# A change to a kernel

A Trainium2 kernel in raw Bass. Each change is traced through the code before it is run; then its result is given, and at the end why.

## The inputs

From the reference program:

~~~python
kernel_name = 'mk_gnn_preln_d1_gnn_r8_5a9f36'
_drawn_inputs = setup_inputs
def setup_inputs(seed: int=0):
    np.random.seed(seed)
    _w = jnp.asarray
    def _rec_inputs():
        import jax
        import jax.numpy as jnp
        _gk = jax.random.key(seed)
        x = -0.000202 + 1 * jax.random.normal(jax.random.fold_in(_gk, 1), (6250, 64), jnp.float32)
        src = jax.random.randint(jax.random.fold_in(_gk, 2), (200000,), 0, 6250, jnp.int32)
        dst = jax.random.randint(jax.random.fold_in(_gk, 3), (200000,), 0, 6250, jnp.int32)
        _o = jnp.argsort(dst, stable=True)
        src = src[_o]
        dst = dst[_o]
        return (x, src, dst)
    x, src, dst = _rec_inputs()
    def _L0_gnn_setup():
        import jax, jax.numpy as jnp
        import numpy as np
        N_NODES = 12500
        N_EDGES = 200000
        D = 64
        def _ngcf_conv(x, W1, W2, src, dst, n_nodes):
            ones = jnp.ones(src.shape[0], dtype=x.dtype)
            deg_out = jnp.clip(jax.ops.segment_sum(ones, src, num_segments=n_nodes), 1.0)
            deg_in = jnp.clip(jax.ops.segment_sum(ones, dst, num_segments=n_nodes), 1.0)
            norm = jax.lax.rsqrt(deg_out[src] * deg_in[dst])
            h_src = x[src]
            h_dst = x[dst]
            msg = (h_src @ W1 + h_src * h_dst @ W2) * norm[:, None]
            agg = jax.ops.segment_sum(msg, dst, num_segments=n_nodes)
            return x @ W1 + agg
        key = jax.random.key(seed)
        ks = jax.random.split(key, 8)
        s = 1.0 / np.sqrt(D)
        return {'x': jax.random.normal(ks[0], (N_NODES, D), dtype=jnp.float32), 'edge_src': jax.random.randint(ks[1], (N_EDGES,), 0, N_NODES, dtype=jnp.int32), 'edge_dst': jax.random.randint(ks[2], (N_EDGES,), 0, N_NODES, dtype=jnp.int32), 'W1_1': jax.random.normal(ks[3], (D, D), dtype=jnp.float32) * s, 'W2_1': jax.random.normal(ks[4], (D, D), dtype=jnp.float32) * s, 'W1_2': jax.random.normal(ks[5], (D, D), dtype=jnp.float32) * s, 'W2_2': jax.random.normal(ks[6], (D, D), dtype=jnp.float32) * s}
    _L0_gnn_all = _L0_gnn_setup()
    _L0_gnn_in = {k: v for k, v in _L0_gnn_all.items() if k in ('W1_1', 'W2_1', 'W1_2', 'W2_2')}
    del _L0_gnn_all
    return {'x': x, 'src': src, 'dst': dst, 'L0_gnn_W1_1': _L0_gnn_in['W1_1'], 'L0_gnn_W2_1': _L0_gnn_in['W2_1'], 'L0_gnn_W1_2': _L0_gnn_in['W1_2'], 'L0_gnn_W2_2': _L0_gnn_in['W2_2']}
def setup_inputs(seed=0):
    import zlib
    import numpy as np
    out = dict(_drawn_inputs(seed))
    spreads = {}
    factors = {}
    for name, (base, spread) in spreads.items():
        noise = np.random.default_rng([zlib.crc32(name.encode()), seed]).standard_normal(out[name].shape)
        drawn = base * np.exp(spread * noise) if base else spread * noise
        out[name] = jnp.asarray(drawn.astype(out[name].dtype))
    for name, factor in factors.items():
        out[name] = (out[name] * factor).astype(out[name].dtype)
    return out
~~~

## The kernel

This version passes the check below. Parts that the changes do not touch are left out, as marked.

~~~python
from contextlib import ExitStack
import concourse.bass as bass
from concourse import mybir
from concourse.alu_op_type import AluOpType as ALU
FP32 = mybir.dt.float32
# ... lines 6 to 11 stand in the diff
U16 = mybir.dt.uint16
ACT = mybir.ActivationFunctionType
AX = mybir.AxisListType
NODES, D, EDGES = 6250, 64, 200000
P, Q = 125, 50
BLOCKS = 49
WORDS = 16
PERWORD = 8
GROUPS = BLOCKS * WORDS
TILES, ROWS = 7, 112
PER_TILE = BLOCKS // TILES
SPAN = 384
STEPS = SPAN // 128
BSTEPS = WORDS * STEPS
GRAIN = 16
ROWLEN = 1600
# ... lines 28 to 43 stand in the diff
KEYLEN = GROUPS * STEPS * 2
STACKLEN = 2 * PER_TILE * SPAN
MID = 24
# ... lines 47 to 51 left out
class Chain:
    def __init__(self, eng, sem):
        self.eng, self.sem, self.n = eng, sem, 0
    def __call__(self, ins):
        self.n += 1
        ins.then_inc(self.sem, 1)
# ... lines 58 to 61 left out
def node_rows(dram, s, b0, b1):
    rows = 32
    if b1 == BLOCKS and b0 == BLOCKS - 1:
        rows = len(range(128 * b0 + s, NODES, 4))
# ... lines 66 to 76 left out
def fast_path(nc, c, x, src, dst, weights, out, flag):
    def sb(name, shape, dt):
        return c.enter_context(nc.sbuf_tensor(name, shape, dt))
    def ps(name, shape, dt=FP32):
        return c.enter_context(nc.psum_tensor(name, shape, dt))
    def sem(name):
        return c.enter_context(nc.semaphore(name))
    stab = nc.dram_tensor("samples", [SROWS, SAMPLES], I32, kind="Internal").ap()
    src_rows = src.rearrange("(r e) -> r e", e=GRAIN)
    dst_rows = dst.rearrange("(r e) -> r e", e=GRAIN)
    dst_main = dst.rearrange("(p c) -> p c", p=SROWS)
    words = sb("words", [128, BLOCKS, Q, WORDS], U16)
# ... lines 89 to 108 stand in the diff
    group0 = sb("group0", [ROWS, TILES], FP32)
    offset = sb("offset", [ROWS, TILES], FP32)
    before = sb("before", [ROWS, TILES], FP32)
    begin = sb("begin", [ROWS, TILES], FP32)
    begin_i = sb("begin_i", [ROWS, TILES], U32)
    ident = sb("ident", [128, 128], FP32)
    identb = sb("identb", [128, 128], BF16)
# ... lines 116 to 126 stand in the diff
    rstd = sb("rstd", [128, BLOCKS], FP32)
    bound = sb("bound", [128, 1], FP32)
# ... lines 129 to 142 left out
    fine = []
# ... lines 144 to 148 left out
    los_flat = los[:].rearrange("p a s c -> p (a s c)")
    los_1, los_2 = los_flat[:, BSTEPS * 128:2 * BSTEPS * 128], los_flat[:, 2 * BSTEPS * 128:]
    dst_i = los_2[0:SROWS, 0:2 * ROWLEN].bitcast(I32)
    later = los_2[0:SROWS, 2 * ROWLEN:2 * ROWLEN + GROUPS]
    first = los_2[0:SROWS, 2 * ROWLEN + GROUPS:2 * ROWLEN + 3 * GROUPS].bitcast(FP32)
    window = los_1[0:ROWS, 0:2 * TILES * SAMPLES].bitcast(I32).rearrange("p (t e) -> p t e", t=TILES)
# ... lines 155 to 175 stand in the diff
    g1 = [work_f[:, (4 + i) * D:(5 + i) * D] for i in range(2)]
    pair = [work_f[:, (6 + 2 * i) * D:(8 + 2 * i) * D].rearrange("p (k f) -> p k f", k=2) for i in range(2)]
    pair_t = [work_f[:, (10 + 2 * i) * D:(12 + 2 * i) * D] for i in range(2)]
    slab = [ps(f"slab{i}", [128, 512]) for i in range(2)]
# ... lines 180 to 182 left out
    bound_ps = turn_t[:, 3 * 128:3 * 128 + D]
# ... lines 184 to 191 left out
    consts = sem("consts")
# ... lines 193 to 196 left out
    x_in = sem("x_in")
    later_ready = sem("later_ready")
    rows_counted = sem("rows_counted")
    row_ready = sem("row_ready")
    window_in = [sem(f"window_in{i}") for i in range(2)]
# ... lines 202 to 233 stand in the diff
    hi0_ready = sem("hi0_ready")
    parts0_ready = sem("parts0_ready")
# ... lines 236 to 249 left out
    totals_ready = sem("totals_ready")
    totals_summed = sem("totals_summed")
# ... lines 252 to 266 stand in the diff
    def pairs_of(u):
        return (STEPS * (u + 1) + 1) // 2
    def pairs_beside(u):
        first = 3 * (u // 2) + 4
        return [m for m in ((first, first + 1) if u % 2 == 0 else (first + 2,)) if m < UNITS * STEPS // 2]
    with nc.Block() as block:
        @block.sync
        def _(sp):
            def load_x():
                sp.wait_ge(x_zeroed, 1)
                for s in range(4):
                    for b0, b1 in ((0, BLOCKS - 1), (BLOCKS - 1, BLOCKS)):
                        part, n = node_rows(x, s, b0, b1)
                        sp.dma_start(x_sb[32 * s:32 * s + n, b0:b1], part).then_inc(x_in, 16)
# ... lines 281 to 299 left out
            for b0, b1 in STORES:
                sp.wait_ge(y_ready, b1)
                for s in range(4):
                    part, n = node_rows(out, s, b0, b1)
                    sp.dma_start(part, x_sb[32 * s:32 * s + n, b0:b1]).then_inc(y_out, 16)
# ... lines 305 to 307 left out
        def _(pool):
            nc.gpsimd.iota(first, [[PERWORD, GROUPS]], base=0, channel_multiplier=0,
                           allow_small_or_imprecise_dtypes=True).then_inc(consts, 1)
            nc.gpsimd.iota(group0[:], [[PERWORD * ROWS, TILES]], base=0, channel_multiplier=PERWORD,
                           allow_small_or_imprecise_dtypes=True).then_inc(consts, 1)
            nc.gpsimd.iota(iota_p[:], [[1, 4], [4, 32]], base=0, channel_multiplier=0,
                           allow_small_or_imprecise_dtypes=True).then_inc(consts, 1)
            nc.gpsimd.iota(of_v[:, 1], [[1, Q - 1]], base=-MID, channel_multiplier=0,
                           allow_small_or_imprecise_dtypes=True).then_inc(consts, 1)
            nc.gpsimd.iota(part_i[:], [[0, 1]], base=0, channel_multiplier=1).then_inc(consts, 1)
            nc.gpsimd.iota(word_no[:], [[1, WORDS]], base=0, channel_multiplier=0,
                           allow_small_or_imprecise_dtypes=True).then_inc(consts, 1)
            nc.gpsimd.memset(identb[:], 0.0).then_inc(consts, 1)
            nc.gpsimd.memset(ident[:], 0.0).then_inc(consts, 1)
# ... lines 322 to 330 stand in the diff
                nc.gpsimd.indirect_dma_start(
                    out=window[:, t, :], out_offset=None, in_=stab,
                    in_offset=bass.IndirectOffsetOnAxis(ap=row_i[:, t:t + 1], axis=0)).then_inc(
                        window_in[min(t, 1)], 16)
            def fetch(t, k):
# ... lines 336 to 358 stand in the diff
                fetch(0, k)
            for t in range(1, TILES):
                find_window(t)
# ... lines 362 to 388 stand in the diff
            v(nc.vector.tensor_copy(iota_pairs, iota_p[:].bitcast(FP32)))
            v(nc.vector.tensor_scalar(part_i[:], part_i[:], 31, None, ALU.bitwise_and))
# ... lines 391 to 396 left out
            nc.vector.tensor_tensor(out=select[:].rearrange("p (w v) -> p w v", w=WORDS),
                                    in0=of_v[:, 2].unsqueeze(1).to_broadcast([96, WORDS, Q - 1]),
                                    in1=mask[:].unsqueeze(2).to_broadcast([96, WORDS, Q - 1]),
                                    op=ALU.mult).then_inc(select_ready, 1)
            dve.wait_ge(dst_in, 32)
# ... lines 402 to 408 stand in the diff
            def find_begin(t0, t1):
                dve.wait_ge(window_in[min(t0, 1)], 16 * (t1 - t0))
                for t in range(t0, t1):
                    v(nc.vector.tensor_scalar(junk[:, t], window[:, t], group0[:, t:t + 1], None,
                                              ALU.is_lt, ALU.add, accum_out=before[:, t:t + 1]))
                v(nc.vector.scalar_tensor_tensor(begin[:, t0:t1], row_f[:, t0:t1], float(SAMPLES), before[:, t0:t1],
# ... lines 415 to 484 stand in the diff
                v(nc.vector.tensor_scalar(scale1[:].bitcast(I32), power[:].bitcast(I32), -1.0, float(254 << 23),
                                          ALU.mult, ALU.add))
                v(nc.vector.tensor_scalar(scale1[:], scale1[:], 2.0 ** 14, None, ALU.mult))
                v(nc.vector.tensor_scalar(unscale1[:], power[:], 2.0 ** -14 / UNIT, None, ALU.mult))
            def unpack(n):
# ... lines 490 to 493 left out
                for s in range(4):
                    to = tile_words[:, n % 2, :, 8 * s:8 * s + 8]
                    if s == 0:
                        ins = nc.vector.tensor_scalar(to, packed, 0x03030303, None, ALU.bitwise_and)
                    else:
                        ins = nc.vector.tensor_scalar(to, packed, 2 * s, 0x03030303, ALU.logical_shift_right,
# ... lines 500 to 539 stand in the diff
                                        in1=rdo_sc0[:, qs].unsqueeze(2).to_broadcast([128, PIECE, D]),
                                        op=ALU.mult).then_inc(scaled_ready, 1)
            def low_piece(i):
                qs = slice(i * PIECE, (i + 1) * PIECE)
                dve.wait_ge(hi0_ready, i + 1)
                nc.vector.tensor_tensor(out=parts0[:, qs, D:2 * D], in0=scaled[:, qs], in1=parts0[:, qs, 0:D],
                                        op=ALU.subtract).then_inc(parts0_ready, 1)
# ... lines 547 to 553 left out
            def sums(n):
# ... lines 555 to 561 left out
                nc.vector.scalar_tensor_tensor(s_sum[a], acc[a][:, D:2 * D], unscale, s_hi[a],
                                               ALU.mult, ALU.add).then_inc(s_ready, 1)
# ... lines 564 to 590 left out
            for n in range(POSITIONS + 1):
                if n > 0:
                    finish(n - 1)
                if n == BLOCKS:
                    dve.wait_ge(root_ready, BLOCKS)
                    nc.vector.tensor_reduce(out=totals[:, 1:2], in_=deg_in[:], axis=AX.X,
                                            op=ALU.add).then_inc(totals_ready, 1)
# ... lines 598 to 608 left out
        def _(pe):
            pe.wait_ge(later_ready, 1)
            for t in range(TILES):
                ins = nc.tensor.matmul(row_ps[0:ROWS, t:t + 1], later[:, t * ROWS:(t + 1) * ROWS], onesb[0:SROWS],
                                       start=True, stop=True)
            ins.then_inc(rows_counted, 1)
            def turn(t):
# ... lines 616 to 621 stand in the diff
                ins.then_inc(turned, 1)
            def weigh_hots(m):
                if m >= 2:
                    pe.wait_ge(weights_ready, m - 1)
                for bank, (u, k) in enumerate(slots(m)):
                    i, t, j = u % 2, u // UPT, u // 2 % PER_TILE
                    if i == 0 and k == 0:
                        pe.wait_ge(stack_in[t % 2][j], 48 * (t // 2 + 1))
                    ins = nc.tensor.matmul(diff[m % 2][:, bank, 0:HALF],
                                           stack[0:80, t % 2, j, k * 128:(k + 1) * 128],
                                           select[0:80, i * HALF:(i + 1) * HALF], start=True, stop=True)
                ins.then_inc(diff_ready, 1)
            def products(u):
                for m in pairs_beside(u):
# ... lines 636 to 654 stand in the diff
                weigh_hots(m)
            for u in range(UNITS):
# ... lines 657 to 663 stand in the diff
            pe.wait_ge(slab_saved, UNITS)
# ... lines 665 to 671 left out
            def weigh(n):
                a = n % 2
                pe.wait_ge(t_saved, n + 1)
                if n >= 2:
                    if n - 2 < BLOCKS:
                        pe.wait_ge(z_used, n - 1)
                    else:
                        pe.wait_ge(y_ready, n - 1 - BLOCKS)
                        pe.wait_ge(z_used, BLOCKS)
                nc.tensor.matmul(turn_z[a][:, 0:D], pair_t[a], wt[:, n // BLOCKS], start=True,
                                 stop=True).then_inc(z_ready, 1)
            for n in range(POSITIONS):
# ... lines 684 to 690 left out
                for q in range(BLOCKS):
                    if n == 0 and q % PIECE == 0:
                        pe.wait_ge(parts0_ready, q // PIECE + 1)
                    if n == BLOCKS and q == BLOCKS - 1:
                        pe.wait_ge(parts1_ready, BLOCKS)
                    ins = nc.tensor.matmul(acc[a][:, 0:width], tiles[:, a, q], parts[:, q, 0:width],
# ... lines 697 to 705 left out
                ins.then_inc(acc_ready, 1)
            turn_pair(POSITIONS - 1)
            weigh(POSITIONS - 1)
# ... lines 709 to 723 stand in the diff
                nc.scalar.activation(to, turn_t[:, 0:STEPS * ROWS].rearrange("e (j i) -> e j i", j=STEPS)
                                     .unsqueeze(3).to_broadcast([128, STEPS, ROWS, 2]), ACT.Copy).then_inc(keys_ready, 1)
            def save_weights(m):
                act.wait_ge(diff_ready, m + 1)
# ... lines 728 to 749 stand in the diff
                for m in pairs_beside(u):
                    save_weights(m)
                if u in SAVE_AFTER:
# ... lines 753 to 761 stand in the diff
            act.wait_ge(deg_ready, 1)
            nc.scalar.activation(rdo[:], rdo[:], ACT.Sqrt).then_inc(deg_rooted, 1)
            for i in range(BLOCKS // PIECE):
                qs = slice(i * PIECE, (i + 1) * PIECE)
                act.wait_ge(scaled_ready, i + 1)
                nc.scalar.activation(parts0[:, qs, 0:D], scaled[:, qs], ACT.Copy).then_inc(hi0_ready, 1)
            def save_t(n):
# ... lines 769 to 771 left out
                nc.scalar.activation(pair_t[n % 2], t_ps[n % 2][:, 0:128], ACT.Copy).then_inc(t_saved, 1)
            for n in range(POSITIONS + 1):
                if n:
                    save_t(n - 1)
                    if n - 1 < BLOCKS:
                        act.wait_ge(g1_ready, n)
                        nc.scalar.activation(parts1[:, n - 1, 0:D], g1[(n - 1) % 2], ACT.Copy).then_inc(hi1_ready, 1)
                        nc.scalar.activation(h[:, n - 1], turn_z[(n - 1) % 2][:, 0:D], ACT.Relu,
                                             scale=rdi[:, n - 1:n]).then_inc(z_used, 1)
# ... lines 781 to 791 left out
def general_start(nc, c, x, src, dst, weights, out):
    kit = Kit()
    def sb(name, shape, dt, c=c):
        return c.enter_context(nc.sbuf_tensor(name, shape, dt))
    def ps(name, shape, c=c, dt=FP32):
        return c.enter_context(nc.psum_tensor(name, shape, dt))
    def sem(name, c=c):
        return c.enter_context(nc.semaphore(name))
    kit.sb, kit.ps, kit.sem = sb, ps, sem
# ... lines 801 to 811 left out
    with ExitStack() as c1:
        sq = sb("e_sq", [P, Q, D], FP32, c1)
        mean = sb("e_mean", [P, Q], FP32, c1)
        var = sb("e_var", [P, Q], FP32, c1)
        loaded = sem("e_loaded", c1)
        steps = sem("e_steps", c1)
        squared = sem("e_squared", c1)
        var_ready = sem("e_var_ready", c1)
        std_ready = sem("e_std_ready", c1)
# ... lines 821 to 861 left out
def general_path(nc, kit):
    x_v, out_v, src, dst = kit.x_v, kit.out_v, kit.src, kit.dst
    sb, ps, sem, tally = kit.sb, kit.ps, kit.sem, kit.tally
    ident, ones, wt, h, rdo, rdi = kit.ident, kit.ones, kit.wt, kit.h, kit.rdo, kit.rdi
    TILES = EDGES // P
    gtab = nc.dram_tensor("g_table", [NODES, D], FP32, kind="Internal").ap()
    stab = nc.dram_tensor("s_table", [NODES + P, D], FP32, kind="Internal").ap()
    with ExitStack() as c:
# ... lines 870 to 884 left out
        rows = sb("e_rows", [P, D], FP32, c)
# ... lines 886 to 906 left out
        def scatter(name, to, gather):
            with ExitStack() as c1:
# ... lines 909 to 916 left out
                added = sem(name + "added", c1)
# ... lines 918 to 993 left out
        turned = sem("e_turned", c)
# ... lines 995 to 998 left out
        h_ready = sem("e_h_ready", c)
        for n, (to, r) in enumerate(((src, rdo), (dst, rdi))):
# ... lines 1001 to 1092 left out
~~~

## The check

Each version is built for the chip and then run in the instruction-level simulator with its race detector on. The run must end, and the outputs must be finite and agree with the reference within bounds. A version can fail by a data race, a semaphore race, a deadlock, NaN or inf, wrong values, a read of memory that it has not written, or a refusal by the build. The simulator fills memory that was never written with NaN and refuses most reads of bytes that still belong to an earlier tile.

## Change 1, to the kernel above

~~~diff
--- before.py
+++ after.py
@@ -6,6 +6,7 @@
 BF16 = mybir.dt.bfloat16
 FP16 = mybir.dt.float16
 FP8 = mybir.dt.float8e4
+FP8E5 = mybir.dt.float8e5
 I32 = mybir.dt.int32
 U32 = mybir.dt.uint32
 I16 = mybir.dt.int16
@@ -28,16 +29,20 @@
 SROWS = EDGES // ROWLEN
 SAMPLES = ROWLEN // GRAIN
 LASTBEGIN = (EDGES - SPAN) // GRAIN
-QW = 50
-LOS_RING = 6
+LOS_RING = 3
 HOT_RING = 4
+SAVED_RING = 3
 EARLY_TILES = 4
 EPS = 1e-5
 UNIT = 2.0 ** -9
+EDGE_UNIT = 2.0 ** -13
+BOTH = 1.0 + 0x3C / 1024.0
+MAGIC = 2.0 ** 23
 SC0 = 2.0 ** 12
 PITCH = 130
 PIECE = 7
 HALF = 8 * (Q - 1)
+COLS = HALF + Q - 1
 UNITS = 2 * BLOCKS
 USTEPS = BSTEPS // 2
 UPT = 2 * PER_TILE
@@ -89,20 +94,20 @@
     x_sb = sb("x_sb", [128, BLOCKS, D], FP32)
     h = sb("h", [128, BLOCKS, D], FP32)
     late = sb("late", [128, BLOCKS * PITCH], FP16)
-    los = sb("los", [128, LOS_RING, USTEPS, 128], BF16)
-    hots = sb("hots", [128, HOT_RING, 2, USTEPS, QW], BF16)
+    los = sb("los", [128, LOS_RING, BSTEPS, 128], BF16)
+    hots = sb("hots", [128, HOT_RING, USTEPS, Q - 1], FP16)
+    saved = sb("saved", [128, SAVED_RING, COLS], FP32)
     mixed = sb("mixed", [128, KEYLEN + STACKLEN], BF16)
     work = sb("work", [128, 4 * SPAN], I32)
     p_rows = sb("p_rows_sb", [ROWS, SPAN], BF16)
-    q_rows = sb("q_rows", [ROWS, 2, SPAN], FP16)
+    q_rows = sb("q_rows", [ROWS, SPAN], FP16)
     rows = sb("rows", [ROWS, 3, SPAN], FP16)
     select = sb("select", [96, WORDS * (Q - 1)], FP16)
     part_i = sb("part_i", [96, 1], I32)
     part_f = sb("part_f", [96, 1], FP32)
     word_no = sb("word_no", [96, WORDS], FP32)
     mask = sb("mask", [96, WORDS], FP32)
-    minus_mid = sb("minus_mid", [128, 1], FP32)
-    hist = sb("hist", [128, Q - 1], FP32)
+    hist = sb("hist", [128, Q - 1], I32)
     last = sb("last", [SROWS, 1], FP32)
     row_f = sb("row_f", [ROWS, TILES], FP32)
     row_i = sb("row_i", [ROWS, TILES], U32)
@@ -116,11 +121,10 @@
     iota_p = sb("iota_p", [128, 128], BF16)
     onesb = sb("onesb", [128, 1], BF16)
     ones = sb("ones", [128, 1], FP32)
-    sixteens = sb("sixteens", [128, 128], BF16)
-    bias = sb("bias", [128, HALF], BF16)
     wt = sb("wt", [128, 2, D], FP32)
     eps = sb("eps", [128, 1], FP32)
-    row_sum = sb("row_sum", [128, BLOCKS], FP32)
+    stats = sb("stats", [128, BLOCKS, 6], FP32)
+    spread = sb("spread", [128, 2, BLOCKS], FP32)
     neg_mean = sb("neg_mean", [128, BLOCKS], FP32)
     var = sb("var", [128, BLOCKS], FP32)
     std = sb("std", [128, BLOCKS], FP32)
@@ -155,21 +159,18 @@
     samples = los_1[0:SROWS, 2 * TILES * SAMPLES:2 * (TILES + 1) * SAMPLES].bitcast(I32)
     junk = los_1[0:ROWS, 2 * (TILES + 1) * SAMPLES:(3 * TILES + 2) * SAMPLES].rearrange("p (t e) -> p t e", t=TILES)
     words_late = flat_words[:, (BLOCKS - 3) * Q * WORDS:].bitcast(FP32)
-    squares = words_late[:, 0:PIECE * D].rearrange("p (q f) -> p q f", f=D)
     wabs = words_late[:, 448:512]
     norms = words_late[:, 512:640]
     of_v = words_late[0:96, 640:640 + 3 * (Q - 1)].rearrange("p (k v) -> p k v", k=3)
     parts0 = los_flat[:, 0:BLOCKS * PITCH].bitcast(FP16).rearrange("p (q c) -> p q c", c=PITCH)
-    scaled = (hots[:].rearrange("p a k s c -> p (a k s c)")[:, 0:2 * BLOCKS * D].bitcast(FP32)
-              .rearrange("p (q f) -> p q f", f=D))
+    scaled = los_flat[:, 128 * 64:128 * 64 + 2 * BLOCKS * D].bitcast(FP32).rearrange("p (q f) -> p q f", f=D)
     keys = mixed[:, 0:KEYLEN].rearrange("p (s t) -> p s t", t=2)
     stack = mixed[:, KEYLEN:KEYLEN + STACKLEN].bitcast(FP16).rearrange("p (a j e) -> p a j e", a=2, j=PER_TILE)
     tiles = mixed[:, 0:Q * 128].bitcast(FP8).rearrange("p (a q c) -> p a q c", a=2, c=128)
     tile_words = mixed[:, 0:Q * 128].bitcast(I32).rearrange("p (a q c) -> p a q c", a=2, c=32)
-    p_i = work[0:ROWS, 0:SPAN]
-    q_i = work[0:ROWS, SPAN:2 * SPAN]
+    q_i = work[0:ROWS, 0:SPAN]
+    p_i = work[0:ROWS, SPAN:2 * SPAN]
     place = work[0:ROWS, 2 * SPAN:3 * SPAN].bitcast(FP32)
-    inside = work[0:ROWS, 3 * SPAN:4 * SPAN].bitcast(FP32)
     work_f = work[:].bitcast(FP32)
     s_hi = [work_f[:, i * D:(i + 1) * D] for i in range(2)]
     s_sum = [work_f[:, (2 + i) * D:(3 + i) * D] for i in range(2)]
@@ -202,32 +203,33 @@
     begin_ready = sem("begin_ready")
     fine_in = [sem(f"fine_in{t}") for t in range(TILES)]
     low_bits = sem("low_bits")
-    q_bits = sem("q_bits")
     p_saved = sem("p_saved")
-    q_saved = sem("q_saved")
+    place_ready = sem("place_ready")
+    exact_ready = sem("exact_ready")
     rows_ready = sem("rows_ready")
     stack_zeroed = sem("stack_zeroed")
     stack_in = [[sem(f"stack_in{a}_{j}") for j in range(PER_TILE)] for a in range(2)]
     select_ready = sem("select_ready")
     diff_ready = sem("diff_ready")
     weights_ready = sem("weights_ready")
+    words_copied = sem("words_copied")
     hist_added = sem("hist_added")
-    pads_zeroed = sem("pads_zeroed")
     turned = sem("turned")
     keys_ready = sem("keys_ready")
     los_ready = sem("los_ready")
-    hots_ready = sem("hots_ready")
     slab_ready = sem("slab_ready")
     slab_saved = sem("slab_saved")
     dve_steps = sem("dve_steps")
     act_steps = sem("act_steps")
     wabs_ready = sem("wabs_ready")
     bound_ready = sem("bound_ready")
+    bound_read = sem("bound_read")
     var_ready = sem("var_ready")
     std_ready = sem("std_ready")
+    rstd_ready = sem("rstd_ready")
     pool_steps = sem("pool_steps")
-    summed = sem("summed")
-    squared = sem("squared")
+    stats_ready = sem("stats_ready")
+    h_ready = sem("h_ready")
     deg_ready = sem("deg_ready")
     deg_rooted = sem("deg_rooted")
     scaled_ready = sem("scaled_ready")
@@ -252,15 +254,17 @@
     y_ready = sem("y_ready")
     y_out = sem("y_out")
     POSITIONS = 2 * BLOCKS
-    DECODE_AFTER = [{UPT * t + 4 + 2 * part: t + 1 for t in range(TILES - 1)} for part in range(3)]
-    SAVE_AFTER = {UPT * t + 4: t + 1 for t in range(TILES - 1)}
-    TURN_AFTER = {UPT * t + 6: t + 1 for t in range(TILES - 1)}
-    KEYS_AFTER = {UPT * t + 7: t + 1 for t in range(TILES - 1)}
+    BEGIN = [max(0, UPT * t - 4) for t in range(TILES - 1)]
+    DECODE = {u0 + after: (t + 1, step) for t, u0 in enumerate(BEGIN) for step, after in enumerate((0, 1, 2, 3, 4, 8, 9))}
+    WEIGH_BESIDE = {u0 // 2 + 4: t + 1 for t, u0 in enumerate(BEGIN)}
+    SAVE_AFTER = {u0 + 4: t + 1 for t, u0 in enumerate(BEGIN)}
+    TURN_AFTER = {u0 + 6: t + 1 for t, u0 in enumerate(BEGIN)}
+    KEYS_AFTER = {u0 + 7: t + 1 for t, u0 in enumerate(BEGIN)}
     FETCH_AFTER = {4 + 2 * (t - 2) + k: (t, k) for t in range(2, TILES) for k in range(2)}
-    FIRST_SCALE, BOUND, SECOND_SCALE = 10, 12, 16
-    NORM_SUM, NORM_CENTRE, NORM_VAR, NORM_STD, NORM_RSTD, NORM_OUT = 18, 22, 27, 42, 45, 47
-    def hist_lag(u):
-        return max(2, 5 - u // UPT)
+    FIRST_SCALE, BOUND, SECOND_SCALE = 5, 12, 8
+    STATS, PER_BLOCK = 6, 4
+    NORM = {u: n for n, u in enumerate(u for u in range(38, UNITS) if u not in DECODE)}
+    STD_AFTER = 55
     STORES = ((0, 16), (16, 32), (32, 42), (42, 48), (48, 49))
     def slots(m):
         return [((2 * m + i) // STEPS, (2 * m + i) % STEPS) for i in range(2)]
@@ -322,9 +326,8 @@
             pool.wait_ge(consts, 8)
             nc.gpsimd.affine_select(out=identb[:], in_=identb[:], compare_op=ALU.not_equal, fill=1.0,
                                     base=0, pattern=[[-1, 128]], channel_multiplier=1).then_inc(consts, 1)
-            nc.gpsimd.memset(sixteens[:], 256.0).then_inc(consts, 1)
-            nc.gpsimd.memset(bias[:, 0:HALF], 256.0).then_inc(consts, 1)
-            nc.gpsimd.memset(minus_mid[:], -float(MID)).then_inc(consts, 1)
+            nc.gpsimd.memset(hist[:].bitcast(FP32), float(2 ** 21)).then_inc(hist_added, 1)
+            nc.gpsimd.memset(words[:, :, Q - 1:Q, :], 0).then_inc(consts, 1)
             pool.wait_ge(row_ready, 1)
             pool.wait_ge(samples_out, 32)
             def find_window(t):
@@ -336,23 +339,67 @@
                 nc.gpsimd.indirect_dma_start(
                     out=fine[t][:, k], out_offset=None, in_=(src_rows, dst_rows)[k],
                     in_offset=bass.IndirectOffsetOnAxis(ap=begin_i[:, t:t + 1], axis=0)).then_inc(fine_in[t], 16)
-            def ones_of(u):
-                pool.wait_ge(weights_ready, pairs_of(u))
-                nc.gpsimd.tensor_scalar(hots[:, u % HOT_RING, 1], hots[:, u % HOT_RING, 0], 1.0, None,
-                                        ALU.min).then_inc(hots_ready, 1)
+            def keep_words(u):
+                pool.wait_ge(slab_saved, u + 1)
+                pool.wait_ge(hist_added, u + 1)
+                nc.gpsimd.tensor_tensor(out=hist[:], in0=hist[:], in1=saved[:, u % SAVED_RING, 0:Q - 1].bitcast(I32),
+                                        op=ALU.add).then_inc(hist_added, 1)
+                low = saved[:, u % SAVED_RING, Q - 1:COLS].bitcast(U16).rearrange("p (w q k) -> p q w k", w=8, k=2)
+                nc.gpsimd.tensor_copy(words[:, u // 2, 0:Q - 1, 8 * (u % 2):8 * (u % 2) + 8],
+                                      low[:, :, :, 0]).then_inc(words_copied, 1)
             p = Chain(pool, pool_steps)
-            def norm_part(i, step):
+            def decode(t, step):
+                sources, targets = fine[t][:, 0], fine[t][:, 1]
+                if step == 0:
+                    pool.wait_ge(fine_in[t], 32)
+                    pool.wait_ge(rows_ready, t)
+                    pool.wait_ge(p_saved, t)
+                    p(nc.gpsimd.tensor_scalar(q_i, sources, -63.5, 1.0 / 128, ALU.add, ALU.mult))
+                elif step == 1:
+                    p(nc.gpsimd.tensor_scalar(p_i, q_i, -128.0, None, ALU.mult))
+                elif step == 2:
+                    nc.gpsimd.tensor_tensor(out=p_i, in0=p_i, in1=sources, op=ALU.add).then_inc(low_bits, 1)
+                elif step == 3:
+                    p(nc.gpsimd.tensor_scalar(q_rows[:], q_i, -float(MID), None, ALU.add))
+                elif step == 4:
+                    nc.gpsimd.tensor_scalar(place, targets, offset[:, t:t + 1], 2048.0, ALU.add,
+                                            ALU.mult).then_inc(place_ready, 1)
+                elif step == 5:
+                    pool.wait_ge(exact_ready, t)
+                    p(nc.gpsimd.tensor_tensor(out=rows[:, 1], in0=q_rows[:], in1=rows[:, 0], op=ALU.mult))
+                else:
+                    nc.gpsimd.tensor_tensor(out=rows[:, 2], in0=q_rows[:], in1=rows[:, 1],
+                                            op=ALU.mult).then_inc(rows_ready, 1)
+            def norm_part(n):
+                mean_e, mean_o = stats[:, :, 1], stats[:, :, 4]
+                if n == 0:
+                    pool.wait_ge(stats_ready, BLOCKS)
+                    p(nc.gpsimd.tensor_tensor(out=neg_mean[:], in0=mean_e, in1=mean_o, op=ALU.add))
+                    p(nc.gpsimd.tensor_tensor(out=spread[:, 0], in0=mean_e, in1=mean_o, op=ALU.subtract))
+                elif n == 1:
+                    p(nc.gpsimd.tensor_scalar(neg_mean[:], neg_mean[:], -0.5, None, ALU.mult))
+                    p(nc.gpsimd.tensor_tensor(out=spread[:, 0], in0=spread[:, 0], in1=spread[:, 0], op=ALU.mult))
+                elif n == 2:
+                    p(nc.gpsimd.tensor_tensor(out=spread[:, 1], in0=stats[:, :, 2], in1=stats[:, :, 5], op=ALU.add))
+                    p(nc.gpsimd.tensor_scalar(spread[:, 0], spread[:, 0], D / 4.0, None, ALU.mult))
+                    nc.gpsimd.tensor_tensor(out=var[:], in0=spread[:, 0], in1=spread[:, 1],
+                                            op=ALU.add).then_inc(var_ready, 1)
+                i, step = (n - 3) // 3, (n - 3) % 3
+                if n < 3 or i >= BLOCKS // PIECE:
+                    return
                 qs = slice(i * PIECE, (i + 1) * PIECE)
                 if step == 0:
-                    pool.wait_ge(summed, i + 1)
-                    p(nc.gpsimd.tensor_scalar(neg_mean[:, qs], row_sum[:, qs], -1.0 / D, None, ALU.mult))
                     p(nc.gpsimd.tensor_tensor(out=h[:, qs], in0=x_sb[:, qs],
                                               in1=neg_mean[:, qs].unsqueeze(2).to_broadcast([128, PIECE, D]),
                                               op=ALU.add))
+                elif step == 1:
+                    if i == 0:
+                        pool.wait_ge(rstd_ready, 1)
+                    p(nc.gpsimd.tensor_tensor(out=h[:, qs], in0=h[:, qs],
+                                              in1=rstd[:, qs].unsqueeze(2).to_broadcast([128, PIECE, D]),
+                                              op=ALU.mult))
                 else:
-                    if i:
-                        pool.wait_ge(var_ready, i)
-                    nc.gpsimd.tensor_tensor(out=squares, in0=h[:, qs], in1=h[:, qs], op=ALU.mult).then_inc(squared, 1)
+                    nc.gpsimd.tensor_scalar(h[:, qs], h[:, qs], 0.0, None, ALU.max).then_inc(h_ready, 1)
             find_window(0)
             pool.wait_ge(begin_ready, 1)
             for k in range(2):
@@ -362,27 +409,27 @@
             nc.gpsimd.affine_select(out=ident[:], in_=ident[:], compare_op=ALU.not_equal, fill=1.0,
                                     base=0, pattern=[[-1, 128]], channel_multiplier=1).then_inc(consts, 1)
             nc.gpsimd.memset(eps[:], EPS).then_inc(consts, 1)
+            pool.wait_ge(consts, 12)
+            nc.gpsimd.memset(norms[0:D], 165.0).then_inc(consts, 1)
+            pool.wait_ge(consts, 13)
+            nc.gpsimd.memset(norms[D:128], 1254.0).then_inc(consts, 1)
             pool.wait_ge(consts, 14)
-            nc.gpsimd.memset(norms[0:D], 165.0).then_inc(consts, 1)
-            pool.wait_ge(consts, 15)
-            nc.gpsimd.memset(norms[D:128], 1254.0).then_inc(consts, 1)
-            pool.wait_ge(consts, 16)
             nc.gpsimd.memset(x_sb[:, BLOCKS - 1:BLOCKS], 0.0).then_inc(x_zeroed, 1)
             pool.wait_ge(begin_ready, 2)
             for k in range(2):
                 fetch(1, k)
             for u in range(UNITS):
-                ones_of(u)
+                keep_words(u)
                 if u in FETCH_AFTER:
                     fetch(*FETCH_AFTER[u])
-                if u >= NORM_CENTRE and u - NORM_CENTRE < 2 * (BLOCKS // PIECE):
-                    norm_part((u - NORM_CENTRE) // 2, (u - NORM_CENTRE) % 2)
+                if u in DECODE:
+                    decode(*DECODE[u])
+                if u in NORM:
+                    norm_part(NORM[u])
         @block.vector
         def _(dve):
             v = Chain(dve, dve_steps)
             nc.vector.memset(stack[0:96], 0.0).then_inc(stack_zeroed, 1)
-            nc.vector.memset(hots[:, :, :, :, Q - 1:QW], 0.0).then_inc(pads_zeroed, 1)
-            nc.vector.memset(hist[:], 0.0).then_inc(hist_added, 1)
             nc.vector.memset(onesb[:], 1.0)
             v(nc.vector.memset(ones[:], 1.0))
             dve.wait_ge(consts, 8)
@@ -402,7 +449,7 @@
             nc.vector.tensor_copy(samples, dst_i[:, GRAIN - 1:ROWLEN:GRAIN]).then_inc(samples_ready, 1)
             v(nc.vector.tensor_copy(last[:], dst_i[:, ROWLEN - 1:ROWLEN]))
             nc.vector.tensor_scalar(later, first, last[:, 0:1], None, ALU.is_gt).then_inc(later_ready, 1)
-            v(nc.vector.tensor_scalar(offset[:], group0[:], -1.0, 3.0, ALU.mult, ALU.add))
+            v(nc.vector.tensor_scalar(offset[:], group0[:], -1.0, 1.0, ALU.mult, ALU.add))
             dve.wait_ge(rows_counted, 1)
             v(nc.vector.tensor_scalar(row_f[:], row_ps[0:ROWS, 0:TILES], float(SROWS - 1), None, ALU.min))
             nc.vector.tensor_copy(row_i[:], row_f[:]).then_inc(row_ready, 1)
@@ -415,70 +462,45 @@
                                                  ALU.mult, ALU.add))
                 nc.vector.tensor_scalar(begin_i[:, t0:t1], begin[:, t0:t1], float(LASTBEGIN), None,
                                         ALU.min).then_inc(begin_ready, 1)
-            def decode_source(t):
-                dve.wait_ge(fine_in[t], 32)
-                if t:
-                    dve.wait_ge(p_saved, t)
-                    dve.wait_ge(q_saved, t)
-                nc.vector.tensor_scalar(p_i, fine[t][:, 0], 127, None, ALU.bitwise_and).then_inc(low_bits, 1)
-                nc.vector.tensor_scalar(q_i, fine[t][:, 0], 7, None,
-                                        ALU.logical_shift_right).then_inc(q_bits, 1)
-            def decode_place(t):
-                v(nc.vector.tensor_scalar(place, fine[t][:, 1], offset[:, t:t + 1], 2048.0, ALU.add, ALU.mult))
-                v(nc.vector.scalar_tensor_tensor(inside, place, 3 * 2048.0, place, ALU.is_ge, ALU.mult))
-                if t:
-                    for j in range(PER_TILE):
-                        dve.wait_ge(stack_in[(t - 1) % 2][j], 48 * ((t - 1) // 2 + 1))
-                v(nc.vector.scalar_tensor_tensor(rows[:, 0].bitcast(I16), inside, 10 * 2048.0, inside, ALU.is_le,
-                                                 ALU.mult))
-            def decode_rows(t):
-                dve.wait_ge(q_saved, t + 1)
-                nc.vector.tensor_tensor(out=rows[:, 1], in0=q_rows[:, 0], in1=rows[:, 0], op=ALU.mult)
-                nc.vector.tensor_tensor(out=rows[:, 2], in0=q_rows[:, 1], in1=rows[:, 0],
-                                        op=ALU.mult).then_inc(rows_ready, 1)
-            def low_hots(u):
-                steps = slice(u * USTEPS, (u + 1) * USTEPS)
-                dve.wait_ge(keys_ready, u // UPT + 1)
-                if u >= LOS_RING:
-                    dve.wait_ge(slab_ready, u - LOS_RING + 1)
-                key = keys[:, steps, :].unsqueeze(2).to_broadcast([128, USTEPS, 64, 2])
+            def decode_first():
+                sources, targets = fine[0][:, 0], fine[0][:, 1]
+                dve.wait_ge(fine_in[0], 32)
+                v(nc.vector.tensor_scalar(q_i, sources, -63.5, 1.0 / 128, ALU.add, ALU.mult))
+                nc.vector.scalar_tensor_tensor(p_rows[:], q_i, -128.0, sources, ALU.mult, ALU.add).then_inc(p_saved, 1)
+                v(nc.vector.tensor_scalar(place, targets, offset[:, 0:1], 2048.0, ALU.add, ALU.mult))
+                v(nc.vector.scalar_tensor_tensor(rows[:, 0].bitcast(U16), place, 8 * 2048.0, place, ALU.is_le, ALU.mult))
+                v(nc.vector.scalar_tensor_tensor(rows[:, 1], q_i, -float(MID), rows[:, 0], ALU.add, ALU.mult))
+                nc.vector.scalar_tensor_tensor(rows[:, 2], q_i, -float(MID), rows[:, 1], ALU.add,
+                                               ALU.mult).then_inc(rows_ready, 1)
+            def weigh(t):
+                dve.wait_ge(place_ready, t)
+                for j in range(PER_TILE):
+                    dve.wait_ge(stack_in[(t - 1) % 2][j], 48 * ((t - 1) // 2 + 1))
+                nc.vector.scalar_tensor_tensor(rows[:, 0].bitcast(U16), place, 8 * 2048.0, place, ALU.is_le,
+                                               ALU.mult).then_inc(exact_ready, 1)
+            def low_hots(b):
+                steps = slice(b * BSTEPS, (b + 1) * BSTEPS)
+                dve.wait_ge(keys_ready, b // PER_TILE + 1)
+                if b >= LOS_RING:
+                    dve.wait_ge(slab_ready, 2 * (b - LOS_RING + 1))
+                key = keys[:, steps, :].unsqueeze(2).to_broadcast([128, BSTEPS, 64, 2])
                 val = (iota_ps.rearrange("e (v t) -> e v t", t=2).unsqueeze(1)
-                       .to_broadcast([128, USTEPS, 64, 2]))
-                nc.vector.tensor_tensor(out=los[:, u % LOS_RING].rearrange("e s (v t) -> e s v t", t=2),
+                       .to_broadcast([128, BSTEPS, 64, 2]))
+                nc.vector.tensor_tensor(out=los[:, b % LOS_RING].rearrange("e s (v t) -> e s v t", t=2),
                                         in0=key, in1=val, op=ALU.is_equal).then_inc(los_ready, 1)
-            def add_hist(u):
-                dve.wait_ge(slab_saved, u + 1)
-                dve.wait_ge(hist_added, u + 1)
-                nc.vector.tensor_tensor(out=hist[:], in0=slab[u % 2][:, HALF:HALF + BLOCKS], in1=hist[:],
-                                        op=ALU.add).then_inc(hist_added, 1)
-            def norm_part(u):
-                i = u - NORM_SUM
-                if 0 <= i < BLOCKS // PIECE:
-                    qs = slice(i * PIECE, (i + 1) * PIECE)
-                    if i == 0:
-                        dve.wait_ge(x_in, 16 * 8)
-                    nc.vector.tensor_reduce(out=row_sum[:, qs], in_=x_sb[:, qs], axis=AX.X,
-                                            op=ALU.add).then_inc(summed, 1)
-                i = (u - NORM_VAR) // 2
-                if (u - NORM_VAR) % 2 == 0 and 0 <= i < BLOCKS // PIECE:
-                    qs = slice(i * PIECE, (i + 1) * PIECE)
-                    dve.wait_ge(squared, i + 1)
-                    nc.vector.tensor_reduce(out=var[:, qs], in_=squares, axis=AX.X, op=ALU.add).then_inc(var_ready, 1)
-                if u == NORM_RSTD:
-                    dve.wait_ge(std_ready, 1)
-                    v(nc.vector.reciprocal(rstd[:], std[:]))
-                i = u - NORM_OUT
-                if 0 <= i < BLOCKS // PIECE:
-                    qs = slice(i * PIECE, (i + 1) * PIECE)
-                    v(nc.vector.scalar_tensor_tensor(h[:, qs], h[:, qs], 0.0,
-                                                     rstd[:, qs].unsqueeze(2).to_broadcast([128, PIECE, D]),
-                                                     ALU.max, ALU.mult))
+            def norm_stats(b):
+                if b == STATS:
+                    dve.wait_ge(x_in, 16 * 8)
+                for q in range(PER_BLOCK * (b - STATS), min(PER_BLOCK * (b - STATS + 1), BLOCKS)):
+                    if q >= 0:
+                        nc.vector.bn_stats(stats[:, q], x_sb[:, q]).then_inc(stats_ready, 1)
             def first_scale():
                 dve.wait_ge(w_in, 64)
                 nc.vector.scalar_tensor_tensor(wabs, wt[:, 0], -1.0, wt[:, 0], ALU.mult, ALU.max).then_inc(wabs_ready, 1)
             def second_scale():
                 dve.wait_ge(bound_ready, 1)
-                v(nc.vector.tensor_reduce(out=bound[:], in_=bound_ps, axis=AX.X, op=ALU.max))
+                nc.vector.tensor_reduce(out=bound[:], in_=bound_ps, axis=AX.X, op=ALU.max).then_inc(bound_read, 1)
+                dve.wait_ge(bound_read, 1)
                 v(nc.vector.tensor_scalar(bound[:], bound[:], 2.0 ** -60, None, ALU.max))
                 v(nc.vector.tensor_scalar(power[:].bitcast(I32), bound[:].bitcast(I32), 0x7F800000, None,
                                           ALU.bitwise_and))
@@ -500,40 +522,35 @@
                                                       ALU.bitwise_and)
                 ins.then_inc(tile_ready, 1)
             find_begin(0, 1)
-            decode_source(0)
-            decode_place(0)
-            decode_rows(0)
-            added = 0
-            for u in range(UNITS):
-                low_hots(u)
-                while added <= u - hist_lag(u):
-                    add_hist(added)
-                    added += 1
-                if u == 1:
+            decode_first()
+            for b in range(BLOCKS):
+                low_hots(b)
+                if b == 0:
                     find_begin(1, TILES)
-                for part, decode in enumerate((decode_source, decode_place, decode_rows)):
-                    if u in DECODE_AFTER[part]:
-                        decode(DECODE_AFTER[part][u])
-                if u == FIRST_SCALE:
+                if b in WEIGH_BESIDE:
+                    weigh(WEIGH_BESIDE[b])
+                if b == FIRST_SCALE:
                     first_scale()
-                if u == SECOND_SCALE:
+                if b == SECOND_SCALE:
                     second_scale()
-                norm_part(u)
-            dve.wait_ge(slab_saved, 4)
-            dve.wait_ge(los_ready, UNITS)
+                norm_stats(b)
+                if b == STD_AFTER // 2 + 2:
+                    dve.wait_ge(std_ready, 1)
+                    nc.vector.reciprocal(rstd[:], std[:]).then_inc(rstd_ready, 1)
+            dve.wait_ge(words_copied, 4)
+            dve.wait_ge(los_ready, BLOCKS)
             dve.wait_ge(diff_ready, UNITS * STEPS // 2)
             unpack(0)
-            while added < UNITS:
-                add_hist(added)
-                added += 1
             dve.wait_ge(hist_added, UNITS + 1)
             nc.vector.tensor_scalar(rdo[:], hist[:], 1.0, None, ALU.max).then_inc(deg_ready, 1)
             nc.vector.memset(parts0[:, :, 128:129], 1.0 / UNIT)
             nc.vector.tensor_reduce(out=totals[:, 0:1], in_=hist[:], axis=AX.X, op=ALU.add)
+            dve.wait_ge(words_copied, UNITS)
             unpack(1)
             dve.wait_ge(deg_rooted, 1)
             v(nc.vector.reciprocal(rdo[:], rdo[:]))
             v(nc.vector.tensor_scalar(rdo_sc0[:], rdo[:], SC0, None, ALU.mult))
+            dve.wait_ge(h_ready, BLOCKS // PIECE)
             def scaled_piece(i):
                 qs = slice(i * PIECE, (i + 1) * PIECE)
                 nc.vector.tensor_tensor(out=scaled[:, qs], in0=h[:, qs],
@@ -616,6 +633,8 @@
                 pe.wait_ge(p_saved, t + 1)
                 if t:
                     pe.wait_ge(keys_ready, t)
+                if t == 2:
+                    pe.wait_ge(bound_read, 1)
                 for j in range(STEPS):
                     ins = nc.tensor.matmul(turn_t[:, j * ROWS:(j + 1) * ROWS], p_rows[:, j * 128:(j + 1) * 128],
                                            identb[0:ROWS, 0:ROWS], start=True, stop=True)
@@ -636,19 +655,17 @@
                     weigh_hots(m)
                 if u >= 2:
                     pe.wait_ge(slab_saved, u - 1)
-                    pe.wait_ge(hist_added, u)
+                pe.wait_ge(weights_ready, pairs_of(u))
+                pe.wait_ge(los_ready, u // 2 + 1)
                 mine = slab[u % 2][:]
-                nc.tensor.matmul(mine[:, 0:HALF], sixteens[:], bias[:], start=True, stop=False, skip_group_check=True)
-                pe.wait_ge(los_ready, u + 1)
-                pe.wait_ge(hots_ready, u + 1)
                 for step in range(USTEPS):
                     group = step // STEPS
-                    both = bass.AP(mine.tensor, mine.offset + group * BLOCKS,
-                                   [mine.ap[0], [HALF - group * BLOCKS, 2], [1, BLOCKS]])
-                    ins = nc.tensor.matmul(both, los[:, u % LOS_RING, step], hots[:, u % HOT_RING, :, step, 0:BLOCKS],
-                                           start=False, stop=(step == USTEPS - 1), skip_group_check=True)
+                    to = bass.AP(mine.tensor, mine.offset, [mine.ap[0], [(group + 1) * BLOCKS, 2], [1, BLOCKS]])
+                    pairs = hots[:, u % HOT_RING, step].bitcast(FP8E5).rearrange("e (v k) -> e k v", k=2)
+                    ins = nc.tensor.matmul(to, los[:, u // 2 % LOS_RING, u % 2 * USTEPS + step], pairs,
+                                           start=(step == 0), stop=(step == USTEPS - 1), skip_group_check=True)
                 ins.then_inc(slab_ready, 1)
-            pe.wait_ge(consts, 11)
+            pe.wait_ge(consts, 9)
             turn(0)
             pe.wait_ge(select_ready, 1)
             for m in range(4):
@@ -657,7 +674,7 @@
                 products(u)
                 if u == BOUND:
                     pe.wait_ge(wabs_ready, 1)
-                    pe.wait_ge(consts, 16)
+                    pe.wait_ge(consts, 14)
                     nc.tensor.matmul(bound_ps, norms, wabs, start=True, stop=True).then_inc(bound_ready, 1)
                 if u in TURN_AFTER:
                     turn(TURN_AFTER[u])
@@ -709,15 +726,9 @@
         @block.scalar
         def _(act):
             def save_source(t):
-                act.wait_ge(low_bits, t + 1)
-                if t:
-                    act.wait_ge(turned, t)
+                act.wait_ge(low_bits, t)
+                act.wait_ge(turned, t)
                 nc.scalar.activation(p_rows[:], p_i, ACT.Copy).then_inc(p_saved, 1)
-                act.wait_ge(q_bits, t + 1)
-                if t:
-                    act.wait_ge(rows_ready, t)
-                nc.scalar.activation(q_rows[:, 0], q_i, ACT.Copy, bias=-float(MID))
-                nc.scalar.activation(q_rows[:, 1], q_i, ACT.Square, bias=minus_mid[0:ROWS, 0:1]).then_inc(q_saved, 1)
             def save_keys(t):
                 act.wait_ge(turned, t + 1)
                 to = keys[:, t * ROWS * STEPS:(t + 1) * ROWS * STEPS, :].rearrange("e (i j) d -> e j i d", j=STEPS)
@@ -728,22 +739,18 @@
                 (u, k), (u1, k1) = slots(m)
                 if u1 >= HOT_RING:
                     act.wait_ge(slab_ready, u1 - HOT_RING + 1)
-                to = hots[:, u % HOT_RING, 0, k]
-                step = ((u1 - u) * 2 * USTEPS + k1 - k) * QW
-                nc.scalar.activation(bass.AP(to.tensor, to.offset, [to.ap[0], [step, 2], [STEPS * QW, 8], [1, BLOCKS]]),
+                to = hots[:, u % HOT_RING, k]
+                step = ((u1 - u) * USTEPS + k1 - k) * BLOCKS
+                nc.scalar.activation(bass.AP(to.tensor, to.offset, [to.ap[0], [step, 2], [STEPS * BLOCKS, 8], [1, BLOCKS]]),
                                      diff[m % 2][:, :, 0:HALF].rearrange("p i (g v) -> p i g v", v=BLOCKS),
-                                     ACT.Relu, scale=1.0 / UNIT).then_inc(weights_ready, 1)
+                                     ACT.Relu, scale=BOTH / EDGE_UNIT).then_inc(weights_ready, 1)
             def save_words(u):
                 act.wait_ge(slab_ready, u + 1)
-                half_words = slab[u % 2][:].bitcast(U16)
-                low = bass.AP(half_words.tensor, half_words.offset,
-                              [half_words.ap[0], [2, Q], [2 * BLOCKS, 8]])
-                nc.scalar.activation(words[:, u // 2, :, 8 * (u % 2):8 * (u % 2) + 8], low,
-                                     ACT.Copy).then_inc(slab_saved, 1)
-            act.wait_ge(consts, 12)
-            save_source(0)
+                if u >= SAVED_RING:
+                    act.wait_ge(words_copied, u - SAVED_RING + 1)
+                nc.scalar.activation(saved[:, u % SAVED_RING], slab[u % 2][:, 0:COLS], ACT.Copy,
+                                     bias=MAGIC).then_inc(slab_saved, 1)
             save_keys(0)
-            act.wait_ge(pads_zeroed, 1)
             for m in range(4):
                 save_weights(m)
             for u in range(UNITS):
@@ -753,9 +760,9 @@
                     save_source(SAVE_AFTER[u])
                 if u in KEYS_AFTER:
                     save_keys(KEYS_AFTER[u])
-                if u == NORM_STD:
-                    act.wait_ge(var_ready, BLOCKS // PIECE)
-                    act.wait_ge(consts, 16)
+                if u == STD_AFTER:
+                    act.wait_ge(var_ready, 1)
+                    act.wait_ge(consts, 14)
                     nc.scalar.activation(std[:], var[:], ACT.Sqrt, scale=1.0 / D,
                                          bias=eps[:, 0:1]).then_inc(std_ready, 1)
                 save_words(u)
~~~

### Trace

1. The hunks in order.
 - Constants: `LOS_RING` 6→3, `SAVED_RING = 3`, `EDGE_UNIT`, `BOTH`, `MAGIC`, `COLS` = 392+49 = 441.
 - Buffers: `los` goes per block, `hots` becomes FP16 without the ones half, `saved`, `stats` and `spread` are new, and `hist` is I32.
 - Aliases: `scaled` moves into `los`; `q_i`/`p_i` swap; `inside` and `squares` go.
 - Semaphores: `place_ready`, `exact_ready`, `words_copied`, `bound_read`, `rstd_ready`, `stats_ready`, `h_ready` are new.
 - Schedule: `BEGIN`, `DECODE`, `WEIGH_BESIDE`, `NORM`, `STD_AFTER`.
 - Pool: memsets, `keep_words`, `decode`, `norm_part`, renumbered `consts`.
 - DVE: `decode_first`, `weigh`, block-wide `low_hots`, `norm_stats`, a changed tail.
 - PE: `bound_read` wait, FP8E5 moving operand. ACT: `save_source`, `save_weights`, `save_words`, Sqrt at `STD_AFTER`.

2. Space. `los` stays at 6·24·128 = 3·48·128 = 18432 elements. `hots` falls from 19200 to 9408 bytes per partition; `saved` adds 5292, `stats` 1176, `spread` 392. The total shrinks. `scaled` spans elements 8192 to 14464 of 18432 and `parts0` ends at 6370, so the two are disjoint.

3. `consts`. Eight increments, then `identb` 9, words pad 10, `ident` 11, `eps` 12, `norms` 13 and 14. The waits of 12, 13 and 14 on Pool and 14 on PE and ACT match. The pad memset shares memory with `words_late`: pads sit at fp32 392–400, 792–800 and 1192–1200, while `wabs` is 448–512, `norms` 512–640 and `of_v` 640–787. No overlap.

4. Encoding. `offset` is now 1 − group0, so valid places are k·2048 with k = 1..8, read as fp16 2^(2k−15), from 2^−13 to 2. Times `BOTH / EDGE_UNIT` this gives 4^v · (1+0x3C/1024). The fp16 low byte is 0x3C, which is 1.0 in e5m2, and the high byte is 4^v, at most 16384. Are negative places harmless? They need float-to-U16 conversion to clamp at 0; the Trainium skill does not say. `q_i` from `(s-63.5)/128` likewise needs round to nearest: s=128 gives 0.504. These two stay as residual value risks.

5. Slab bank. `to` has strides `(group + 1) * BLOCKS` and 1: low bytes go to columns 0–48 (histogram), high bytes to 49(g+1), ending at 441. Step 0 has `start=True`; groups 1..7 first touch columns whose bits are clear and overwrite, while columns 0–48 accumulate, as the Trainium skill's PSUM page describes. `saved` adds 2^23, so the low 16 bits are the word. Histogram bits: initial 0x4A000000 plus 98 additions of 0x4B000000; 74 + 75·98 = 7424 = 29·256, so the top byte wraps to 0 and the integer count remains. The GPSIMD page states that a `tensor_tensor` add with both inputs and the output all one 32-bit integer dtype is exact and wrapping there.

6. `los` ring. `low_hots(b)` for b ≥ 3 waits `slab_ready` 2(b−2), meaning units through 2(b−3)+1 are finished; at b=3 that is 2. PE reads `u // 2 % LOS_RING` after `los_ready` u//2+1. The window in slot 1 is consumed by `find_begin(1, TILES)` at b=0, before b=1 overwrites it. Closed.

7. Decode. `BEGIN` = 0, 10, 24, 38, 52, 66. Tile 1: Pool steps at u = 0,1,2,3,4,8,9; `weigh(1)` at b=4 waits `place_ready` 1 (Pool u=4); step 5 at u=8 waits `exact_ready` 1; `rows_ready` becomes 2 at u=9. PE first needs tile 1's stack for m=21, beside u=11. Tile 6: steps end at u=75, `weigh(6)` is at b=37, and the stack is needed at u=81. `p_i` is protected by `pool.wait_ge(p_saved, t)`, and `place` by the `exact_ready` wait. No cycle here.

8. Bound. PE sends the matmul at u=12, DVE reads it at b=8, after `low_hots(8)`, so block 6 is available to PE. `turn(2)` at u=16 waits `bound_read` 1, which keeps PE off that bank during the DVE read. Closed.

9. `saved` ring and counts. `keep_words(u)` raises `words_copied` to u+1. ACT's `save_words(u)` waits `act.wait_ge(words_copied, u - SAVED_RING + 1)`, i.e. u−2. First waiting trip u=3 needs 1, from `keep_words(0)`. So ACT may finish at most three units beyond Pool's last kept unit. Does anything on Pool wait for ACT further ahead than that?

10. Norm schedule. `NORM` enumerates units from 38 that are not in `DECODE`. `DECODE` holds 38–42, 46, 47, 52–56, 60, 61 and so on. The free units are 43, 44, 45, 48, 49, ..., giving n = 0, 1, 2, 3, 4. At u=45, n=2 increments `var_ready`. At u=48, n=3: i=0, step 0, centring. At u=49, n=4: (4−3)//3 = 0, (4−3)%3 = 1, so `if i == 0: pool.wait_ge(rstd_ready, 1)` is met. Pool has by then run `keep_words(49)`, so `words_copied` can reach 50 and no more until the wait passes.

11. Who supplies `rstd_ready`? Only the DVE reciprocal at `b == STD_AFTER // 2 + 2` = 29, after `dve.wait_ge(std_ready, 1)`. `std_ready` is incremented by ACT's Sqrt in its trip `u == STD_AFTER` = 55. To arrive there ACT must finish `save_words(53)` and `save_words(54)`. `save_words(52)` waits `words_copied` 50 and passes. `save_words(53)` waits 51, which is `keep_words(50)`, the Pool trip after the blocked wait. `save_words(54)` would need 52.

12. Can queue behaviour open it? The wait on Pool precedes `keep_words(50)` in the same stream, and ACT's wait precedes the Sqrt in its stream. The Sqrt is only in the trip of u=55. Thus Pool(49) → `rstd_ready` → DVE b=29 → `std_ready` → ACT u=55 → `words_copied` 51 → Pool(50), a closed cycle independent of timing. PE then stops on `slab_saved`, and DVE stops at or before b=29.

13. Remaining places. `unpack(0)` after `words_copied` 4, `los_ready` 49 and `diff_ready` 147 covers its reads and the `mixed` overlay. `scaled` is written after the `h_ready` 7 wait. FP8 with a 16-bit partner already occurs in `acc` as `tiles` with `parts`; a mixed product is not new in kind. `bn_stats` on 64 fp32 elements writes six values per block, matching `stats`.

14. Weighing. The conversion questions of step 4 and any late value error lie on results that need the run to end. The cycle of steps 9–12 is certain on every schedule and stops the run around unit 53. No race or build refusal was found ahead of it. The forecast is a deadlock.

Verdict before the run: it deadlocks (chance of passing: 3 in 100).

### Result

The version deadlocked.

~~~text
DeadlockException: Deadlock detected!
simulate(): machine quiescent with 8 timeline(s) still parked — deadlock:
  Core 0: ACT waits for PL, PL waits for DVE, DVE waits for ACT.
  The program has branches, so an instruction said to be still to come may never run.
  Core 0: ACT is stuck at I-12317 (Activation, kernel.py:751): words_copied (Sem143) is 50 and must be >= 51. PL I-632 (TensorCopy, kernel.py:348) would add 1, but comes 3 instructions after I-627, where PL is stuck; 47 more instructions would add to it.
  Core 0: PL is stuck at I-627 (TensorTensor, kernel.py:398): rstd_ready (Sem157) is 0 and must be >= 1. DVE I-1139 (Reciprocal, kernel.py:539) would add 1, but DVE is stuck at it.
  Core 0: DVE is stuck at I-1139 (Reciprocal, kernel.py:539): std_ready (Sem156) is 0 and must be >= 1. ACT I-12332 (Activation, kernel.py:766) would add 1, but comes 11 instructions after I-12317, where ACT is stuck.
  Core 0: PE is stuck at I-4877 (EventSemaphore, just before kernel.py:649): weights_ready (Sem142) is 85 and must be >= 86. ACT I-12320 (Activation, kernel.py:744) would add 1, but comes 2 instructions after I-12317, where ACT is stuck; 61 more instructions would add to it.
  Core 0: SP is stuck at I-185 (EventSemaphore, just before kernel.py:300): rows_ready (Sem124) is 5 and must be >= 6. PL I-699 (TensorTensor, kernel.py:371) would add 1, but comes 49 instructions after I-627, where PL is stuck; 1 more instruction would add to it.
~~~

## Trying a fix

Steps 10 to 12 found this cycle: `words_copied` 50 against 51, with `rstd_ready` and `std_ready` at 0. `STD_AFTER = 55` set it off. The Sqrt trip must lie from 46, after Pool's `var_ready`, to 53; 50 also moves the reciprocal to b=27.

~~~diff
--- before.py
+++ after.py
@@ -265,5 +265,5 @@
     STATS, PER_BLOCK = 6, 4
     NORM = {u: n for n, u in enumerate(u for u in range(38, UNITS) if u not in DECODE)}
-    STD_AFTER = 55
+    STD_AFTER = 50
     STORES = ((0, 16), (16, 32), (32, 42), (42, 48), (48, 49))
     def slots(m):
~~~

ACT reaches the Sqrt in trip 50 after `save_words(49)`, which needs `words_copied` 48, while Pool can supply 50 before its wait. `var_ready` comes from Pool's trip 45. DVE's b=27 needs `slab_ready` 50, and PE's unit 49 needs only `slab_saved` 48, so neither closes a new cycle. Buffers and counts are unchanged. The rounding and clamping conversions and the tail, never reached before, remain the risk. Chance of passing: 85 in 100.

The patched version passed the check.

The patched version passed; it was not run on a chip. It opens the cycle and cures the fault. It keeps the whole change except the Sqrt's place, five trips earlier, and the reciprocal's, at b=27 instead of 29.

Two forecast readings are false. `save_words(49)` does not need "`words_copied` 48": 49 − 3 + 1 = 47. "PE's unit 49 needs only `slab_saved` 48" omits `weights_ready` 77 and `stack_in[1][5]` 96, both in `weigh_hots(78)`, and `los_ready` 25; the run that passed obtained all three.

## Why change 1 failed

The deciding rule comes from the code: each wait stands ahead of the increment the next engine needs, in the waiting engine's own stream. A chip would hang too, an unsatisfiable set of semaphore waits.

Before the change, `save_words` had no direct wait on Pool (its `slab_ready` depended on Pool through PE's wait for `hots_ready`, among others), and DVE did the multiply by `rstd` in its own stream. Pool's part of the norm waited for no result of the Sqrt.

The trace in hindsight. Steps 9 to 12 decided it, with the right cycle.

Step 12 is false in "PE then stops on `slab_saved`". The message has PE at `weights_ready`. That is `weigh_hots(87)` beside u=55 (3·27 + 4 + 2 = 87, wait m − 1 = 86), which stands before the `slab_saved` wait.

Step 4's rounding and clamping doubts did not decide the case. The patched version keeps those lines and passed in the simulator; a chip stays open.

To carry over. When a change adds a bounded ring between engines, or moves a wait among engines that share one, bound how far each may run ahead, then check every wait placed at a fixed unit: its producer's unit must be reachable before the ring blocks.
